# A change to a kernel

A Trainium2 kernel in Tile for eight cores. Each change is traced through the code before it is run; then its result is given, and at the end why.

## The inputs

From the reference program:

~~~python
kernel_name = 'mk_sandwich_d1_jaxref_r8_531cce'
~~~

The reference program's inputs, by name, type and shape, before any split over the cores:

~~~text
L0_attn_x: bfloat16 [4, 1024, 128]
L0_attn_wq: bfloat16 [128, 32]
L0_attn_bq: bfloat16 [32]
L0_attn_wqc: bfloat16 [32, 0]
L0_attn_bqc: bfloat16 [0]
L0_attn_wqr: bfloat16 [128, 128]
L0_attn_bqr: bfloat16 [128]
L0_attn_wkv: bfloat16 [128, 32]
L0_attn_bkv: bfloat16 [32]
L0_attn_wkr: bfloat16 [128, 128]
L0_attn_bkr: bfloat16 [128]
L0_attn_wkc: bfloat16 [32, 0]
L0_attn_bkc: bfloat16 [0]
L0_attn_wv: bfloat16 [32, 128]
L0_attn_bv: bfloat16 [128]
L0_attn_wo: bfloat16 [128, 128]
L0_attn_bo: bfloat16 [128]
L0_ffn_ln_scale: bfloat16 [128]
L0_ffn_ln_bias: bfloat16 [128]
L0_ffn_gate_w: bfloat16 [8, 128]
L0_ffn_Wg: bfloat16 [8, 128, 256]
L0_ffn_Wu: bfloat16 [8, 128, 256]
L0_ffn_Wd: bfloat16 [8, 256, 128]
L0_ffn_sWg: bfloat16 [128, 256]
L0_ffn_sWu: bfloat16 [128, 256]
L0_ffn_sWd: bfloat16 [256, 128]
~~~

## The kernel

This version passes the check below.

~~~python
import math
import numpy as np
import ml_dtypes
import concourse.bass as bass
import concourse.tile as tile
from concourse import mybir
F32 = mybir.dt.float32
BF16 = mybir.dt.bfloat16
ACT = mybir.ActivationFunctionType
ALU = mybir.AluOpType
NE = 8
SCALE = 1.0 / math.sqrt(8.0)
def input_shard_spec():
    return {"L0_attn_x": (("core_a", "core_b"), None, None)}
def _tables():
    inv = 1.0 / 10000.0 ** (np.arange(0, 128, 2, dtype=np.float32) / 128)
    ang = np.arange(1024, dtype=np.float32)[:, None] * inv[None, :]
    emb = np.concatenate([ang, ang], axis=-1)
    cos = np.cos(emb).T.astype(np.float32)
    sin = np.sin(emb).T.astype(np.float32)
    sin[:64] *= -1.0
    cs = np.stack([cos, sin], axis=1)
    own = cs.reshape(128, 2, 4, 128, 2)
    csk = cs.reshape(128, 2, 4, 256)
    csm = np.stack([np.concatenate([csk, own[..., h]], axis=3).transpose(0, 2, 1, 3)
                    for h in range(2)])
    i = np.arange(128)[:, None] % 64
    k = np.arange(128)[None, :]
    ml = np.stack([np.where((k - h + 1) // 2 - 1 == i, -30000.0, 0.0) for h in range(2)])
    mr = (i >= np.arange(64)[None, :]).astype(np.float32)
    dm = np.concatenate([ml, np.stack([mr, mr])], axis=2)
    bf = ml_dtypes.bfloat16
    return csm.astype(bf), dm.astype(bf)
def kernel(tc, ins, outs):
    nc = tc.nc
    out = outs[0]
    g = {k: ins["L0_" + k] for k in (
        "attn_x", "attn_wqr", "attn_bqr", "attn_wkv", "attn_bkv", "attn_wkr", "attn_bkr",
        "attn_wv", "attn_bv", "attn_wo", "attn_bo", "ffn_ln_scale", "ffn_ln_bias",
        "ffn_gate_w", "ffn_Wg", "ffn_Wu", "ffn_Wd", "ffn_sWg", "ffn_sWu", "ffn_sWd")}
    x = g["attn_x"]
    csm_np, dm_np = _tables()
    csm_d = nc.inline_tensor(csm_np, name="csm_tab")
    dm_d = nc.inline_tensor(dm_np, name="dm_tab")
    idb_d = nc.inline_tensor(np.eye(128).astype(ml_dtypes.bfloat16), name="idb_tab")
    idf_d = nc.inline_tensor(np.eye(128).astype(np.float32), name="idf_tab")
    pm = np.zeros((128, 8), np.float32)
    for p in range(128):
        pm[p, (p // 8) % 8] = 1.0
    pm_d = nc.inline_tensor(np.repeat(pm[:, :, None], 128, axis=2).astype(ml_dtypes.bfloat16), name="pm_tab")
    half = nc.sync.partition_id() % 2
    half_pe = nc.tensor.partition_id() % 2
    from contextlib import ExitStack
    with ExitStack() as es:
        cst = es.enter_context(tc.sbuf_pool(name="cst", bufs=1))
        wrk = es.enter_context(tc.sbuf_pool(name="wrk", bufs=2))
        hpool = es.enter_context(tc.sbuf_pool(name="hp", bufs=4))
        ppool = es.enter_context(tc.sbuf_pool(name="pp", bufs=8))
        big = es.enter_context(tc.psum_pool(name="big", bufs=2))
        accp = es.enter_context(tc.psum_pool(name="accp", bufs=1))
        gup = es.enter_context(tc.psum_pool(name="gup", bufs=2))
        sml = es.enter_context(tc.psum_pool(name="sml", bufs=1))
        def T(shape, dt, name):
            return cst.tile(shape, dt, name=name)
        xk = T([128, 8, 128], BF16, "xk")
        xr = x[0].rearrange("(j p) e -> p j e", p=128)
        idb = T([128, 128], BF16, "idb")
        wk = T([128, 192], BF16, "wk")
        wq = T([128, 192], BF16, "wq")
        csm = T([128, 4, 2, 384], BF16, "csm")
        brow = T([128, 4, 192], BF16, "brow")
        oneb = T([128, 256], BF16, "oneb")
        rowb = T([10, 128], BF16, "rowb")
        wkv = T([128, 128], BF16, "wkv")
        wv = T([128, 128], BF16, "wv")
        xo = T([128, 4, 128], BF16, "xo")
        dm = T([128, 192], BF16, "dm")
        pmk = T([128, 8, 128], BF16, "pmk")
        idf = T([128, 128], F32, "idf")
        wob = T([128, 128], BF16, "wob")
        bo1 = T([1, 128], BF16, "bo1")
        vz = T([128, 8, 4, 160], BF16, "vz")
        epsc = T([128, 1], F32, "epsc")
        dum = T([128, 1], F32, "dum")
        EN = mybir.EngineType
        ends = {}
        def later(inst, eng):
            tc.add_manual_dep(inst.ins, ends[eng].ins.name, NOSYNC, reason="after the head")
            return inst
        NOSYNC = mybir.DependencyInfo(mybir.DependencyClass.NoSync, mybir.DependencyReason.DATA)
        with tc.manual_schedule(engines={EN.DVE, EN.PE, EN.Activation, EN.Pool}):
            nc.vector.memset(epsc[:], 1e-5)
            nc.vector.memset(oneb[:], 1.0)
            nc.gpsimd.memset(brow[:].bitcast(F32), 0.0)
            nc.gpsimd.memset(wkv[:], 0.0)
            nc.gpsimd.memset(wv[:], 0.0)
            dps = sml.tile([128, 512], F32, name="dps", tag="sml")
            nc.tensor.matmul(dps[:, 0:128], lhsT=oneb[:, 0:128], rhs=oneb[:].rearrange("p (a w) -> p a w", a=2)[:, bass.ds(half_pe, 1), :], start=True, stop=True)
            for n in range(22):
                nc.tensor.matmul(dps[:, 0:256], lhsT=oneb[:, 0:128], rhs=oneb[:], start=True, stop=True)
            for j in range(8):
                nc.vector.memset(vz[:, j].bitcast(F32), 0.0)
            mhalf = T([128, 8], F32, "mhalf")
            nc.gpsimd.memset(mhalf[:], -0.5)
            nc.sync.dma_start(out=xk[:, 0:2, :], in_=xr[:, 0:2, :])
            nc.scalar.activation(dum[:], epsc[:], ACT.Gelu)
            nc.sync.dma_start(out=xk[:, 2:4, :], in_=xr[:, 2:4, :])
            nc.sync.dma_start(out=wk[:, 0:128], in_=g["attn_wkr"][:, :])
            nc.gpsimd.dma_start(out=brow[0:1, 0, 0:128], in_=g["attn_bkr"][:].unsqueeze(0))
            nc.gpsimd.dma_start(out=brow[0:1, 1, 0:128], in_=g["attn_bqr"][:].unsqueeze(0))
            nc.sync.dma_start(out=wq[:, 0:128], in_=g["attn_wqr"][:, :])
            nc.scalar.dma_start(out=xk[:, 4:8, :], in_=xr[:, 4:8, :])
            nc.scalar.dma_start(out=idb[:], in_=idb_d[:, :])
            nc.gpsimd.dma_start(out=brow[0:1, 2, 0:32], in_=g["attn_bkv"][:].unsqueeze(0))
            nc.gpsimd.dma_start(out=brow[0:1, 3, 0:128], in_=g["attn_bv"][:].unsqueeze(0))
            nc.sync.dma_start(out=csm[:, 0], in_=csm_d[bass.ds(half, 1), :, 0].squeeze(0))
            nc.scalar.dma_start(out=wkv[:, 0:32], in_=g["attn_wkv"][:, :])
            nc.sync.dma_start(out=csm[:, 1], in_=csm_d[bass.ds(half, 1), :, 1].squeeze(0))
            nc.sync.dma_start(out=wv[0:32, :], in_=g["attn_wv"][:, :])
            nc.sync.dma_start(out=pmk[:], in_=pm_d[:, :, :])
            nc.sync.dma_start(out=csm[:, 2:4], in_=csm_d[bass.ds(half, 1), :, 2:4].squeeze(0))
            nc.sync.dma_start(out=dm[:], in_=dm_d[bass.ds(half, 1), :, :].squeeze(0))
            nc.sync.dma_start(out=wob[:], in_=g["attn_wo"][:, :])
            nc.sync.dma_start(out=bo1[:], in_=g["attn_bo"][:].unsqueeze(0))
            nc.sync.dma_start(out=rowb[0:8, :], in_=g["ffn_gate_w"][:, :])
            nc.sync.dma_start(out=rowb[8:9, :], in_=g["ffn_ln_scale"][:].unsqueeze(0))
            nc.sync.dma_start(out=rowb[9:10, :], in_=g["ffn_ln_bias"][:].unsqueeze(0))
            nc.sync.dma_start(out=xo[:], in_=x[0].rearrange("(c p h) e -> h p c e", p=128, h=2)[bass.ds(half, 1)].squeeze(0))
            nc.sync.dma_start(out=idf[:], in_=idf_d[:, :])
            WG = T([128, 9, 256], BF16, "WG")
            WU = T([128, 9, 256], BF16, "WU")
            WD = T([128, 9, 2, 128], BF16, "WD")
            nc.sync.dma_start(out=WG[:, 8, :], in_=g["ffn_sWg"][:, :])
            nc.sync.dma_start(out=WU[:, 8, :], in_=g["ffn_sWu"][:, :])
            nc.sync.dma_start(out=WD[:, 8], in_=g["ffn_sWd"][:, :].rearrange("(i p) d -> p i d", p=128))
            nc.sync.dma_start(out=WG[:, 0:8, :], in_=g["ffn_Wg"].rearrange("n e i -> e n i"))
            nc.sync.dma_start(out=WU[:, 0:8, :], in_=g["ffn_Wu"].rearrange("n e i -> e n i"))
            for i in range(2):
                nc.sync.dma_start(out=WD[:, 0:8, i, :], in_=g["ffn_Wd"][:, 128 * i:128 * i + 128, :].rearrange("n p d -> p n d"))
            st = T([128, 8, 6], F32, "st")
            mv = T([128, 8, 2], F32, "mv")
            rs = T([128, 8], F32, "rs")
            sd = T([128, 8], F32, "sd")
            xn = T([128, 8, 128], BF16, "xn")
            xnT = T([128, 8, 128], BF16, "xnT")
            xnv = xnT[:].rearrange("p j (r h) -> p j h r", h=2)
            kq = T([128, 4, 384], BF16, "kq")
            qz = T([128, 8, 512], BF16, "qz")
            ckv = T([128, 1024], BF16, "ckv")
            gelus = []
            slow = [False]
            kqm = T([128, 3, 384], BF16, "kqm")
            kqx = T([128, 3], F32, "kqx")
            hb = T([128, 16], BF16, "hb")
            gflag = T([1, 1], mybir.dt.int32, "gflag")
            def bound():
                later(nc.vector.tensor_tensor(kqm[:, 0:2], kq[:, 0:2, :], kq[:, 2:4, :], ALU.max), "DVE")
                nc.vector.tensor_tensor(kqm[:, 2], kqm[:, 0], kqm[:, 1], ALU.max)
                nc.vector.reduce_max(kqx[:], kqm[:, 2].rearrange("p (n w) -> p n w", w=128), axis=mybir.AxisListType.X)
                later(nc.gpsimd.memset(hb[:], 0.0), "Pool")
                for i in range(2):
                    later(nc.gpsimd.tensor_copy(hb[64 * i:64 * i + 64, 8 * i:8 * i + 8], pmk[64 * i:64 * i + 64, :, 0]), "Pool")
                nc.vector.tensor_scalar(kqx[:], kqx[:], 1.0e15, 0.25, ALU.min, ALU.max)
                nc.gpsimd.tensor_tensor(yb[0][:, 128:130], kqx[:, 0:2], kqx[:, 2:3].to_broadcast([128, 2]), ALU.mult)
            def verdict():
                bd = sml.tile([16, 16], F32, name="bd", tag="sml")
                nc.tensor.matmul(bd[:], lhsT=hb[:], rhs=ev[0][:, :, 128:130], start=True, stop=True)
                over = wrk.tile([16, 16], F32, name="over")
                cnt = wrk.tile([16, 1], F32, name="cnt")
                nc.vector.tensor_scalar(over[:], bd[:], 60.0 * math.sqrt(8.0), None, ALU.is_gt)
                nc.vector.reduce_sum(cnt[:], over[:], axis=mybir.AxisListType.X)
                yield
                tot = sml.tile([1, 1], F32, name="tot", tag="sml")
                nc.tensor.matmul(tot[:], lhsT=cnt[:], rhs=ones[0:16, 0:1], start=True, stop=True)
                nc.vector.tensor_copy(gflag[:], tot[:])
                yield
            def st_stats(s):
                for j in (2 * s, 2 * s + 1):
                    nc.vector.bn_stats(st[:, j, :], xk[:, j, :])
                for j in (2 * s, 2 * s + 1):
                    nc.vector.bn_aggr(mv[:, j, :], st[:, j, :])
                sl = slice(2 * s, 2 * s + 2)
                nc.vector.tensor_scalar(sd[:, sl], mv[:, sl, 1], 1e-5, None, ALU.add)
                ends["Pool"] = nc.gpsimd.tensor_tensor(rs[:, sl], sd[:, sl], mhalf[:, 0:2], ALU.pow)
            tps = {}
            def st_norm(s):
                sl = slice(2 * s, 2 * s + 2)
                pool_, tag_ = ((gup, "gu"), (gup, "gu"), (accp, "acc"), (sml, "sml"))[s]
                tp = tps[s] = pool_.tile([128, 2, 128], BF16, name="tp", tag=tag_)
                for i in range(2):
                    j = 2 * s + i
                    nc.vector.tensor_scalar(xn[:, j, :], xk[:, j, :], mv[:, j, 0:1], rs[:, j:j + 1], ALU.subtract, ALU.mult)
                    nc.tensor.transpose(tp[:, i, :], xn[:, j, :], idb[:])
            Ms, bbs, vvs, ts = {}, {}, {}, {}
            def st_xnT(s):
                nc.scalar.copy(xnT[:, 2 * s:2 * s + 2, :], tps[s][:])
            def st_mm(s):
                bb = bbs[s] = gup.tile([128, 512], F32, name="bb", tag="gu")
                M = Ms[s] = big.tile([128, 2, 512], F32, name="M", tag="big")
                for i in (1, 0):
                    for (w_, n, c0, wd, rhs) in ((wk, 0, 0, 256, xnT[:, 2 * s:2 * s + 2, :]),
                                                 (wq, 1, 256, 128, xnv[:, 2 * s:2 * s + 2, bass.ds(half_pe, 1), :])):
                        o = bb[:, c0:c0 + wd] if i else M[:, 0, c0:c0 + wd]
                        nc.tensor.matmul(o, lhsT=w_[:, 64 * i:64 * i + 128], rhs=rhs, start=True, stop=False)
                        nc.tensor.matmul(o, lhsT=brow[:, n, 64 * i:64 * i + 128], rhs=oneb[:, 0:wd], start=False, stop=True)
                nc.tensor.matmul(M[:, 1, 0:256], lhsT=wkv[:], rhs=xnT[:, 2 * s:2 * s + 2, :], start=True, stop=False)
                nc.tensor.matmul(M[:, 1, 0:256], lhsT=brow[:, 2, 0:128], rhs=oneb[:], start=False, stop=True)
            def st_bt(s):
                bt = hpool.tile([128, 384], BF16, name="bt")
                t1 = hpool.tile([128, 384], BF16, name="t1")
                t2 = hpool.tile([128, 384], BF16, name="t2")
                ts[s] = t1, t2
                nc.scalar.copy(bt[:], bbs[s][:, 0:384])
                ts[s] += (bt,)
                if s < 3:
                    ends["Pool"] = nc.gpsimd.tensor_tensor(t2[:], bt[:], csm[:, s, 1, :], ALU.mult)
            def st_t1(s):
                nc.vector.tensor_tensor(ts[s][0][:], Ms[s][:, 0, 0:384], csm[:, s, 0, :], ALU.mult)
            def st_add(s):
                if s == 3:
                    nc.vector.tensor_tensor(ts[s][1][:], ts[s][2][:], csm[:, s, 1, :], ALU.mult)
                nc.vector.tensor_add(ts[s][0][:], ts[s][0][:], ts[s][1][:])
            def st_kq(s):
                gelus.append(nc.scalar.activation(kq[:, s, :], ts[s][0][:], ACT.Gelu))
            def st_ckv(s):
                gelus.append(nc.scalar.activation(ckv[:, 256 * s:256 * s + 256], Ms[s][:, 1, 0:256], ACT.Gelu))
            def st_qz(s):
                nc.vector.tensor_tensor(qz[:, :, 128 * s:128 * s + 128], kq[:, s, 256:384].unsqueeze(1).to_broadcast([128, 8, 128]), pmk[:], ALU.mult)
            def st_v(s):
                if s % 2 == 0:
                    pool_, tag_ = ((accp, "acc"), (sml, "sml"))[s // 2]
                    vvs[s] = pool_.tile([128, 2, 2, 128], F32, name="vv", tag=tag_)
                    vvs[s + 1] = vvs[s]
                for i in range(2):
                    j = 2 * s + i
                    ends["PE"] = nc.tensor.matmul(vvs[s][:, s % 2, i, :], lhsT=ckv[:, 128 * j:128 * j + 128], rhs=wv[:], start=True, stop=True)
            def st_vz(s):
                for i in range(2):
                    j = 2 * s + i
                    ends["DVE"] = nc.vector.tensor_copy(vz[:, j].rearrange("p r (m w) -> p r m w", w=40)[:, :, :, 0:8],
                                          vvs[s][:, s % 2, i, :].rearrange("p (r m d) -> p r m d", r=4, m=4))
            def fill(n, pool_=sml, tag_="sml"):
                d = pool_.tile([128, 512], F32, name="dps", tag=tag_)
                for _ in range(n):
                    nc.tensor.matmul(d[:, 0:256], lhsT=oneb[:, 0:128], rhs=oneb[:], start=True, stop=True)
            st_stats(0)
            nc.gpsimd.tensor_copy(wk[:, 128:192], wk[:, 0:64])
            nc.gpsimd.tensor_copy(brow[0:1, 0:2, 128:192], brow[0:1, 0:2, 0:64])
            st_stats(1)
            nc.gpsimd.tensor_copy(wq[:, 128:192], wq[:, 0:64])
            st_norm(0)
            st_xnT(0)
            fill(2)
            st_stats(2)
            st_norm(1)
            st_xnT(1)
            st_mm(0)
            st_stats(3)
            st_norm(2)
            st_bt(0)
            st_xnT(2)
            st_mm(1)
            st_norm(3)
            st_t1(0)
            st_bt(1)
            st_ckv(0)
            st_xnT(3)
            st_mm(2)
            st_t1(1)
            st_add(0)
            st_bt(2)
            st_kq(0)
            fill(4, accp, "acc")
            st_ckv(1)
            st_mm(3)
            st_t1(2)
            st_add(1)
            st_bt(3)
            st_kq(1)
            st_ckv(2)
            st_v(0)
            fill(4)
            st_t1(3)
            st_add(2)
            st_qz(0)
            st_kq(2)
            st_ckv(3)
            st_v(1)
            st_add(3)
            st_kq(3)
            st_v(2)
            st_v(3)
            fill(4, gup, "gu")
            st_vz(0)
            st_qz(1)
            st_vz(1)
            st_qz(2)
            st_qz(3)
            st_vz(2)
            st_vz(3)
        em = T([128, 4, 32], BF16, "em")
        ones = T([128, 128], F32, "ones")
        ebase = T([128, 16], F32, "ebase")
        gco = T([128, 8], F32, "gco")
        mr8 = T([128, 4, 8], F32, "mr8")
        later(nc.gpsimd.memset(em[:], 0.0), "Pool")
        for m in range(4):
            later(nc.gpsimd.memset(em[:, m, 8 * m:8 * m + 8], 1.0), "Pool")
        later(nc.gpsimd.memset(ones[:], 1.0), "Pool")
        later(nc.gpsimd.memset(ebase[:], math.e), "Pool")
        later(nc.gpsimd.memset(mr8[:], 3.0e38), "Pool")
        later(nc.gpsimd.memset(gco[:, 0:2], 1.0 + 1e-5), "Pool")
        later(nc.gpsimd.memset(gco[:, 2:8], 1e-5), "Pool")
        wst = T([128, 6], F32, "wst")
        wmv = T([128, 2], F32, "wmv")
        wo32 = T([128, 128], F32, "wo32")
        bo32 = T([1, 128], F32, "bo32")
        colb = T([128, 10], F32, "colb")
        gws = T([128, 8], F32, "gws")
        gwl = T([128, 8], F32, "gwl")
        gcb = T([128, 8], F32, "gcb")
        bst = T([1, 6], F32, "bst")
        bob = T([128, 128], F32, "bob")
        bmv = T([1, 2], F32, "bmv")
        bvc = T([128, 1], F32, "bvc")
        def consts():
            later(nc.vector.bn_stats(wst[:], wob[:]), "DVE")
            nc.vector.bn_aggr(wmv[:], wst[:])
            nc.vector.tensor_scalar(wo32[:], wob[:], wmv[:, 0:1], None, ALU.subtract)
            later(nc.vector.bn_stats(bst[:], bo1[:]), "DVE")
            nc.vector.bn_aggr(bmv[:], bst[:])
            nc.vector.tensor_scalar(bo32[:], bo1[:], bmv[:, 0:1], None, ALU.subtract)
            cb_ps = sml.tile([128, 10], BF16, name="cb_ps", tag="sml")
            pe(nc.tensor.transpose(cb_ps[:], rowb[:], idb[0:10, 0:10]))
            nc.vector.tensor_copy(colb[:], cb_ps[:])
            yield
            bc_ps = sml.tile([128, 1], F32, name="bc_ps", tag="sml")
            pe(nc.tensor.matmul(bc_ps[:], lhsT=brow[:, 3, 0:128], rhs=oneb[:, 0:1], start=True, stop=True))
            nc.vector.tensor_copy(bvc[:], bc_ps[:])
            yield
            bw_ps = sml.tile([1, 128], F32, name="bw_ps", tag="sml")
            pe(nc.tensor.matmul(bw_ps[:], lhsT=bvc[:], rhs=wo32[:], start=True, stop=True))
            nc.vector.tensor_add(bo32[:], bo32[:], bw_ps[:])
            yield
            bb_ps = sml.tile([128, 128], F32, name="bb_ps", tag="sml")
            pe(nc.tensor.matmul(bb_ps[:], lhsT=ones[0:1, :], rhs=bo32[:], start=True, stop=True))
            nc.vector.tensor_copy(bob[:], bb_ps[:])
            nc.vector.tensor_scalar(gws[:], colb[:, 0:8], colb[:, 8:9], None, ALU.mult)
            nc.vector.tensor_scalar(gwl[:], colb[:, 0:8], colb[:, 9:10], None, ALU.mult)
            gc_ps = sml.tile([128, 8], F32, name="gc_ps", tag="sml")
            yield
            pe(nc.tensor.matmul(gc_ps[:], lhsT=ones[:], rhs=gwl[:], start=True, stop=True))
            nc.vector.tensor_copy(gcb[:], gc_ps[:])
            yield
            bound()
        yb = [T([128, 130 if c == 0 else 128], BF16, f"yb{c}") for c in range(4)]
        ev = [T([128, 8, 130 if c == 0 else 128], BF16, f"ev{c}") for c in range(4)]
        ysl = T([128, 4, 128], BF16, "ysl")
        evs = T([128, 8, 512], BF16, "evs")
        ccs = ExitStack()
        es.callback(ccs.close)
        cc = ccs.enter_context(tc.collective(replica_groups=[list(range(8))], shared_outs=[e_[:] for e_ in ev], sems=4))
        ov = out.rearrange("b (c p h) e -> c p b h e", p=128, h=2)
        def share(c):
            inc = cc.remote_dma_broadcast_einops(ev[c][:], yb[c][:], remote_sem=cc.sems[c], repeat="R p f -> S p R f")
            cc.wait_inc(cc.sems[c], inc, acquire=[ev[c][:]])
            if c < 3:
                stores(c, ev[c][:, :, 0:128])
        def stores(c, src):
            sv = src.rearrange("p (b h) e -> p b h e", h=2)
            if c == 0 or slow[0] and c < 3:
                for h in range(2):
                    (nc.gpsimd if slow[0] else nc.sync).dma_start(out=ov[c, :, :, h], in_=sv[:, :, h])
            else:
                nc.sync.dma_start(out=ov[c], in_=sv)
        def groups_of(c):
            per_m = [[(m, j, 2 * c if j <= 2 * c else 2 * c + 1, 128 if j <= 2 * c else 64) for j in range(2 * c + 2)] for m in range(4)]
            if c == 0:
                gs = [per_m[0] + per_m[1], per_m[2] + per_m[3]]
            elif c == 1:
                gs = per_m
            elif c == 2:
                gs = []
                for h in range(2):
                    gs += [per_m[2 * h][0:4], per_m[2 * h + 1][0:4], per_m[2 * h][4:6] + per_m[2 * h + 1][4:6]]
            else:
                gs = []
                for m in range(4):
                    gs += [per_m[m][0:4], per_m[m][4:8]]
            res = []
            for gr in gs:
                o, lst = 0, []
                for (m, j, q0, w) in gr:
                    lst.append((m, j, q0, w, o))
                    o += w
                res.append((lst, o))
            return res
        def emit_scores(c, lst, W):
            Ps = []
            for rp in range(2):
                S = big.tile([128, 2, 512], F32, name="S", tag="big")
                P = ppool.tile([128, 2, 512], BF16, name="P")
                for (m, j, q0, w, off) in lst:
                    for i in range(2):
                        pe(nc.tensor.matmul(S[:, i, off:off + w],
                                            lhsT=kq[64 * i:64 * i + 64, j // 2, 128 * (j % 2):128 * (j % 2) + 128],
                                            rhs=qz[64 * i:64 * i + 64, 4 * rp + m, 64 * q0:64 * q0 + w], start=True, stop=(j < 2 * c),
                                            skip_group_check=True))
                    if j >= 2 * c:
                        for i in range(2):
                            pe(nc.tensor.matmul(S[:, i, off:off + 64], lhsT=dm[64 * i:64 * i + 64, 0:128], rhs=dm[64 * i:64 * i + 64, 128:192],
                                                start=False, stop=True, skip_group_check=True))
                exps.append(nc.scalar.activation(P[:, :, 0:W], S[:, :, 0:W], ACT.Exp, scale=SCALE))
                ei = exps[-1]
                if c == 0:
                    for gi_ in gelus:
                        tc.add_manual_dep(ei.ins, gi_.ins.name, mybir.DependencyInfo(mybir.DependencyClass.NoSync, mybir.DependencyReason.DATA),
                                          reason="table order")
                Ps.append(P)
                yield Ps
        accs, started = {}, {}
        last_pe = [None]
        exps = []
        pe_order = [True]
        def pe(inst):
            if pe_order[0]:
                if last_pe[0] is not None:
                    tc.add_manual_dep(inst.ins, last_pe[0].ins.name, NOSYNC, reason="PE order")
                last_pe[0] = inst
            return inst
        def emit_av(c, lst, Ps, last):
            if c not in accs:
                accs[c] = accp.tile([128, 2, 128], F32, name="acc", tag="acc")
                started[c] = [False] * 4
            acc = accs[c]
            for idx, (m, j, q0, w, off) in enumerate(lst):
                c0 = 64 * (q0 - 2 * c)
                for t in range(2):
                    for r in range(4):
                        lw = vz[:, j, r, 32 * m:32 * m + 32] if t == 0 else em[:, m, :]
                        pe(nc.tensor.matmul(acc[32 * r:32 * r + 32, t, c0:128], lhsT=lw, rhs=Ps[r % 2][:, r // 2, off:off + w],
                                            start=not started[c][r], stop=(last and idx == len(lst) - 1 and t == 1),
                                            skip_group_check=True))
                        started[c][r] = True
        def ln_stats(src, name, sqrt=False):
            s6 = wrk.tile([128, 6], F32, name=name + "s6")
            m2 = wrk.tile([128, 2], F32, name=name + "m2")
            v = wrk.tile([128, 1], F32, name=name + "v")
            r_ = wrk.tile([128, 1], F32, name=name + "r")
            nc.vector.bn_stats(s6[:], src)
            nc.vector.bn_aggr(m2[:], s6[:])
            if sqrt:
                nc.scalar.activation(v[:], m2[:, 1:2], ACT.Sqrt, bias=epsc[:])
                nc.vector.reciprocal(r_[:], v[:])
            else:
                nc.vector.tensor_scalar(v[:], m2[:, 1:2], 1e-5, None, ALU.add)
                nc.gpsimd.tensor_tensor(r_[:], v[:], mhalf[:, 0:1], ALU.pow)
            return m2, r_
        fs = {}
        work = []
        finals = []
        def front(c, src, f):
            m2, r_ = ln_stats(src, "a")
            yield
            x1 = f["x1"] = wrk.tile([128, 128], F32, name="x1")
            nc.vector.scalar_tensor_tensor(x1[:], in0=src, scalar=r_[:], in1=xo[:, c, :], op0=ALU.mult, op1=ALU.add)
            m1, r1 = ln_stats(x1[:], "b")
            yield
            xf = f["xf"] = wrk.tile([128, 128], F32, name="xf")
            (nc.gpsimd if c < 3 else nc.vector).tensor_scalar(xf[:], x1[:], m1[:, 0:1], r1[:], ALU.subtract, ALU.mult)
            rv = wrk.tile([128, 1], F32, name="rv")
            r2 = f["r2"] = wrk.tile([128, 1], F32, name="r2")
            nc.gpsimd.tensor_tensor(rv[:], r1[:], r1[:], ALU.mult)
            nc.gpsimd.tensor_tensor(rv[:], rv[:], m1[:, 1:2], ALU.mult)
            nc.gpsimd.tensor_scalar(rv[:], rv[:], 1.0, 1e-5, ALU.mult, ALU.add)
            nc.gpsimd.tensor_tensor(r2[:], rv[:], mhalf[:, 0:1], ALU.pow)
            yield
        def project(oT):
            a_ps = sml.tile([128, 128], F32, name="a_ps", tag="sml")
            pe(nc.tensor.matmul(a_ps[:], lhsT=oT[:], rhs=wo32[:], start=True, stop=True))
            a_sb = wrk.tile([128, 128], F32, name="a_sb")
            nc.vector.tensor_add(a_sb[:], a_ps[:], bob[:])
            return a_sb
        def logits(c, f):
            lt = f["lt"] = wrk.tile([128, 16], F32, name="lt")
            nc.vector.scalar_tensor_tensor(lt[:, 0:8], in0=f["lg_ps"][:], scalar=f["r2"][:], in1=gcb[:], op0=ALU.mult, op1=ALU.add)
            nc.vector.max(lt[:, 8:16], lt[:, 0:8])
        def select(c, f):
            nsel = wrk.tile([128, 8], F32, name="nsel")
            msel = f["msel"] = wrk.tile([128, 8], F32, name="msel")
            nc.vector.tensor_copy(mr8[:, c, 0:2], f["lt"][:, 8:10])
            nc.vector.match_replace(out=nsel[:], in_to_replace=mr8[:, c, :], in_values=f["lt"][:, 0:8], imm_value=3.0e38)
            nc.vector.tensor_scalar(msel[:], nsel[:], 3.0e38, None, ALU.is_equal)
        def weights(f, ex):
            w = wrk.tile([128, 8], F32, name="w")
            s2 = wrk.tile([128, 1], F32, name="s2")
            nc.vector.scalar_tensor_tensor(w[:], in0=ex[:, 8:16], scalar=1.0, in1=gco[:], op0=ALU.mult, op1=ALU.mult, accum_out=s2[:])
            nc.vector.reciprocal(s2[:], s2[:])
            nc.vector.scalar_tensor_tensor(w[:], in0=ex[:, 0:8], scalar=s2[:], in1=f["msel"][:], op0=ALU.mult, op1=ALU.mult)
            f["w"] = w
        def guarded():
            slow[0] = True
            del work[:], tq[:], hq[:], finals[:]
            neg = T([128, 256], F32, "neg")
            msk = T([128, 2, 128], mybir.dt.uint32, "msk")
            mps = gup.tile([128, 512], F32, name="mps", tag="gu")
            nc.vector.memset(neg[:], -1.0e37)
            nc.vector.memset(msk[0:64, 1, :], 1)
            nc.vector.memset(msk[64:128, 0, :], 0)
            for a in range(2):
                nc.tensor.matmul(mps[64 * a:64 * a + 64, 0:128], lhsT=dm[64 * a:64 * a + 64, 128:192], rhs=dm[64 * a:64 * a + 64, 0:128], start=True, stop=True)
                nc.vector.tensor_scalar(msk[64 * a:64 * a + 64, a, :], mps[64 * a:64 * a + 64, 0:128], -1.0, None, ALU.is_lt)
            for c in range(4):
                nk = 2 * c + 2
                op = sml.tile([128, 2, 128], F32, name="oa_s", tag="sml")
                for m in range(4):
                    for r in range(4):
                        i, m8 = r // 2, 4 * (r % 2) + m
                        S = big.tile([128, 1024], F32, name="S_s", tag="big")
                        for s in range(c + 1):
                            nc.tensor.matmul(S[:, 256 * s:256 * s + 256], lhsT=qz[64 * i:64 * i + 64, m8, 128 * c:128 * c + 128],
                                             rhs=kq[64 * i:64 * i + 64, s, 0:256], start=True, stop=True)
                        nc.vector.copy_predicated(S[:, 256 * c:256 * c + 256], msk[:].rearrange("p a k -> p (a k)"), neg[:])
                        mx = wrk.tile([128, 1], F32, name="mx_s")
                        nc.vector.reduce_max(mx[:], S[:, 0:128 * nk], axis=mybir.AxisListType.X)
                        nc.vector.tensor_scalar(mx[:], mx[:], -SCALE, None, ALU.mult)
                        Pq = wrk.tile([128, 1024], BF16, name="P_s")
                        nc.scalar.activation(Pq[:, 0:128 * nk], S[:, 0:128 * nk], ACT.Exp, scale=SCALE, bias=mx[:])
                        pt = gup.tile([128, 8, 128], BF16, name="pt_s", tag="gu")
                        for j in range(nk):
                            nc.tensor.transpose(pt[:, j, :], Pq[:, 128 * j:128 * j + 128], idb[:])
                        Pk = wrk.tile([128, 8, 128], BF16, name="Pk_s")
                        nc.scalar.copy(Pk[:, 0:nk], pt[:, 0:nk])
                        for t in range(2):
                            for j in range(nk):
                                lw = vz[:, j, r, 32 * m:32 * m + 32] if t == 0 else em[:, m, :]
                                nc.tensor.matmul(op[32 * r:32 * r + 32, t, :], lhsT=lw, rhs=Pk[:, j, :], start=(m == 0 and t == 0 and j == 0),
                                                 stop=(m == 3 and t == 1 and j == nk - 1), skip_group_check=True)
                oa = wrk.tile([128, 2, 128], F32, name="oa")
                nc.vector.tensor_copy(oa[:], op[:])
                for _ in chain(c, oa):
                    pass
                while work or tq or hq:
                    unit_experts()
                while finals:
                    step(finals)
            with tc.collective(replica_groups=[list(range(8))], shared_outs=[evs[:]], sems=1) as c2:
                inc = c2.remote_dma_broadcast_einops(evs[:], ysl[:].rearrange("p c e -> p (c e)"), remote_sem=c2.sems[0], repeat="R p f -> S p R f")
                c2.wait_inc(c2.sems[0], inc, acquire=[evs[:]])
            for c in range(3):
                stores(c, evs[:, :, 128 * c:128 * c + 128])
            nc.vector.tensor_copy(ev[3][:], evs[:, :, 384:512])
        def chain(c, oa):
            f = fs[c] = {}
            rden = wrk.tile([128, 128], F32, name="rden")
            oT = wrk.tile([128, 128], F32, name="oT")
            nc.vector.reciprocal(rden[:, 0:64], oa[:, 1, 0:64])
            yield
            yield
            nc.vector.reciprocal(rden[:, 64:128], oa[:, 1, 64:128])
            nc.gpsimd.tensor_mul(oT[:], oa[:, 0, :], rden[:])
            yield
            yield
            yield
            yield
            yield
            a_sb = project(oT)
            fr = front(c, a_sb[:], f)
            next(fr)
            yield
            yield
            next(fr)
            yield
            yield
            next(fr)
            yield
            yield
            yield
            yield
            yield
            yield
            xfp = sml.tile([128, 128], F32, name="xfp", tag="sml")
            pe(nc.tensor.transpose(xfp[:], f["xf"][:], idf[:]))
            xfT = wrk.tile([128, 128], F32, name="xfT")
            xfb = f["xfb"] = wrk.tile([128, 128], BF16, name="xfb")
            nc.vector.tensor_copy(xfT[:], xfp[:])
            nc.vector.tensor_copy(xfb[:], xfT[:])
            yield
            work.extend((c, e) for e in (8, 0, 1, 2, 3, 4, 5, 6, 7))
            f["fo"] = [wrk.tile([128, 128], F32, name=f"fo{n}") for n in range(2)]
            f["used"] = [False, False]
            yield
            lg_ps = f["lg_ps"] = sml.tile([128, 8], F32, name="lg_ps", tag="sml")
            pe(nc.tensor.matmul(lg_ps[:], lhsT=xfT[:], rhs=gws[:], start=True, stop=True))
            logits(c, f)
            nmx = wrk.tile([128, 1], F32, name="nmx")
            nc.vector.tensor_scalar(nmx[:], f["lt"][:, 8:9], -1.0, None, ALU.mult)
            select(c, f)
            yield
            ex = wrk.tile([128, 16], F32, name="ex")
            nc.scalar.activation(ex[:], f["lt"][:], ACT.Exp, bias=nmx[:])
            yield
            yield
            yield
            weights(f, ex)
            yield
        def add_y(f, n, e, y):
            fo, used = f["fo"][n], f["used"]
            if e == 8 and not pe_order[0]:
                nc.scalar.copy(fo[:], y)
            elif e == 8:
                nc.vector.tensor_copy(fo[:], y)
            elif not used[n] and not pe_order[0]:
                nc.scalar.activation(fo[:], y, ACT.Copy, scale=f["w"][:, e:e + 1])
            elif not used[n]:
                nc.vector.tensor_scalar(fo[:], y, f["w"][:, e:e + 1], None, ALU.mult)
            else:
                nc.vector.scalar_tensor_tensor(fo[:], in0=y, scalar=f["w"][:, e:e + 1], in1=fo[:], op0=ALU.mult, op1=ALU.add)
            used[n] = True
        def down(y, h_, e_, first=True, last=True):
            for i in range(2):
                pe(nc.tensor.matmul(y, lhsT=h_[:, 128 * i:128 * i + 128], rhs=WD[:, e_, i, :], start=(first and i == 0), stop=(last and i == 1)))
        def gate_up(o, c, e, xu=None):
            xb = fs[c]["xfb"][:]
            for k_, W_, x_ in ((0, WG, xb), (1, WU, xb if xu is None else xu)):
                for i in range(2):
                    pe(nc.tensor.matmul(o[:, 256 * k_ + 128 * i:256 * k_ + 128 * i + 128], lhsT=W_[:, e, 128 * i:128 * i + 128], rhs=x_,
                                        start=True, stop=True))
        def final(c):
            f = fs[c]
            fo = f["fo"][0]
            if f["used"][1]:
                nc.vector.tensor_add(fo[:], fo[:], f["fo"][1][:])
            m3, r3 = ln_stats(fo[:], "c", c == 3 and not slow[0])
            yield
            eng = nc.gpsimd if c < 3 else nc.vector
            eng.tensor_scalar(fo[:], fo[:], m3[:, 0:1], r3[:], ALU.subtract, ALU.mult)
            eng.tensor_add(ysl[:, c] if slow[0] else yb[c][:, 0:128], fo[:], f["x1"][:])
            if not slow[0]:
                share(c)
            yield
        tq, hq = [], []
        def unit_experts():
            new, y = None, None
            if work:
                c, e = work.pop(0)
                gu = gup.tile([128, 512], F32, name="gu", tag="gu")
                gate_up(gu, c, e)
                th = hpool.tile([128, 256], BF16, name="th")
                nc.scalar.activation(th[:], gu[:, 0:256], ACT.Tanh, scale=0.5)
                new = (c, e, gu, th)
            if hq:
                c2, e2, h2 = hq.pop(0)
                y = sml.tile([128, 128], F32, name="y1", tag="sml")
                down(y[:], h2, e2)
            if tq:
                product()
            if y is not None:
                add_y(fs[c2], 0, e2, y[:])
                if e2 == 7:
                    finals.append(final(c2))
            if new:
                tq.append(new)
        def product():
            c1, e1, gu1, th1 = tq.pop(0)
            h1 = hpool.tile([128, 256], BF16, name="h1")
            nc.vector.scalar_tensor_tensor(h1[:], in0=th1[:], scalar=1.0, in1=gu1[:, 0:256], op0=ALU.add, op1=ALU.mult)
            nc.vector.scalar_tensor_tensor(h1[:], in0=h1[:], scalar=0.5, in1=gu1[:, 256:512], op0=ALU.mult, op1=ALU.mult)
            hq.append((c1, e1, h1))
        def step(q):
            while q:
                try:
                    return next(q[0]) or 0
                except StopIteration:
                    q.pop(0)
            return 0
        sets = [(c, lst, W, gi == len(groups_of(c)) - 1) for c in range(4) for gi, (lst, W) in enumerate(groups_of(c))]
        cg = [consts()]
        avq = []
        cq = []
        def flush_av(u):
            if avq and (u is None or avq[0][0] <= u):
                _, c, lst, Ps, last = avq.pop(0)
                emit_av(c, lst, Ps, last)
                if last and c < 3:
                    oa = wrk.tile([128, 2, 128], F32, name="oa")
                    nc.vector.tensor_copy(oa[:], accs[c][:])
                    cq.append(chain(c, oa))
        EN = mybir.EngineType
        u = 0
        warmups = {1: 8, 2: 0, 3: 0}
        for (c, lst, W, lastg) in sets:
            for rp, Ps in enumerate(emit_scores(c, lst, W)):
                if u in warmups:
                    if u == 1:
                        wps = gup.tile([128, 512], F32, name="wps", tag="gu")
                    for _ in range(warmups[u]):
                        pe(nc.tensor.matmul(wps[:, 0:256], lhsT=oneb[:, 0:128], rhs=oneb[:], start=True, stop=True))
                flush_av(u)
                if u >= 3:
                    step(cg)
                step(cq)
                step(cq)
                unit_experts()
                step(finals)
                u += 1
            h = (len(lst) + 1) // 2
            avq.append((u + 1, c, lst[:h], Ps, False))
            avq.append((u + 2, c, lst[h:], Ps, lastg))
        while avq:
            flush_av(None)
        while cq:
            step(cq)
        pe_order[0] = False
        with tc.manual_schedule(engines={EN.DVE, EN.PE, EN.Activation, EN.Pool}):
            def tail_experts(c, items, slots, scaled=()):
                f = fs[c]
                pairs = [items[i:i + 2] for i in range(0, len(items), 2)]
                ys = []
                acc = None
                slots = list(slots)
                def new_y():
                    slots.append(slots.pop(0))
                    pool_, tag_ = slots[-1]
                    return pool_.tile([128, 2, 128], F32, name="y", tag=tag_)
                def load(pair):
                    gu = big.tile([128, 2, 512], F32, name="gu2", tag="big")
                    for _ in range(dummies[0]):
                        nc.tensor.matmul(gu[:, 0, :], lhsT=qz[:, 0, 0:128], rhs=qz[:, 1, :], start=True, stop=True)
                    for n, e in enumerate(pair):
                        gate_up(gu[:, n], c, e, f["xs"][:, scaled.index(e), :] if e in scaled else None)
                    th = hpool.tile([128, 2, 256], BF16, name="th2")
                    nc.scalar.activation(th[:, 0:len(pair)], gu[:, 0:len(pair), 0:256], ACT.Silu)
                    return pair, gu, th
                def sums():
                    for n, e, y in ys.pop(0):
                        add_y(f, n, e, y)
                nxt = load(pairs.pop(0)) if pairs else None
                yield
                mine = [h for h in hq if h[0] == c]
                if mine:
                    y = new_y()
                    for n, (_, e_, h_) in enumerate(mine):
                        down(y[:, n, :], h_, e_)
                    ys.append([(n, e_, y[:, n, :]) for n, (_, e_, h_) in enumerate(mine)])
                loaded = [nxt] if nxt else []
                if pairs:
                    loaded.append(load(pairs.pop(0)))
                while loaded:
                    pair, gu, th = loaded.pop(0)
                    n2 = len(pair)
                    h1 = hpool.tile([128, 2, 256], BF16, name="h2")
                    nc.vector.tensor_mul(h1[:, 0:n2], th[:, 0:n2], gu[:, 0:n2, 256:512])
                    plain = [(n, e) for n, e in enumerate(pair) if e not in scaled]
                    if plain:
                        y = new_y()
                    for n, e in plain:
                        down(y[:, n, :], h1[:, n], e)
                    for n, e in enumerate(pair):
                        if e in scaled:
                            if acc is None:
                                acc = new_y()
                            down(acc[:, 0, :], h1[:, n], e, e == scaled[0], e == scaled[-1])
                    while scaled and ys and "w" not in f:
                        yield True
                    early = bool(scaled and ys)
                    if early:
                        sums()
                    if pairs:
                        while set(scaled) & set(pairs[0]) and "xs" not in f:
                            yield True
                        loaded.append(load(pairs.pop(0)))
                    yield
                    while len(ys) == 1 and "w" not in f:
                        yield True
                    if ys and not early:
                        sums()
                        yield
                    if plain:
                        ys.append([(n, e, y[:, n, :]) for n, e in plain])
                while "w" not in f:
                    yield True
                while ys:
                    if len(ys) == 1 and len(ys[0]) == 1 and f["used"][1]:
                        nc.vector.tensor_add(f["fo"][0][:], f["fo"][0][:], f["fo"][1][:])
                        f["used"][1] = False
                    sums()
                if acc is not None:
                    nc.vector.tensor_add(f["fo"][0][:], f["fo"][0][:], f["fo"][1][:])
                    f["used"][1] = False
                    nc.vector.tensor_add(f["fo"][0][:], f["fo"][0][:], acc[:, 0, :])
                yield from final(c)
            def tail_chain(c, warm):
                f = fs[c] = {}
                rden = wrk.tile([128, 128], F32, name="rden")
                oT = wrk.tile([128, 128], F32, name="oT")
                oa = accs[c]
                nc.vector.reciprocal(rden[:, 0:64], oa[:, 1, 0:64])
                nc.vector.reciprocal(rden[:, 64:128], oa[:, 1, 64:128])
                nc.vector.tensor_mul(oT[:], oa[:, 0, :], rden[:])
                warm(3)
                a_ps = sml.tile([128, 128], F32, name="a_ps", tag="sml")
                nc.tensor.matmul(a_ps[:], lhsT=oT[:], rhs=wo32[:], start=True, stop=True)
                d = accp.tile([128, 512], F32, name="dps", tag="acc")
                keep.append(d)
                yield 1
                a_sb = wrk.tile([128, 128], F32, name="a_sb")
                nc.vector.tensor_add(a_sb[:], a_ps[:], bob[:])
                vd = verdict()
                for n, _ in enumerate(front(c, a_sb[:], f)):
                    if n < 2:
                        next(vd)
                        yield 2 if n == 0 else 1
                spin(8)
                xfp = sml.tile([128, 128], F32, name="xfp", tag="sml")
                nc.tensor.transpose(xfp[:], f["xf"][:], idf[:])
                spin(5)
                xfT = wrk.tile([128, 128], F32, name="xfT")
                xfb = f["xfb"] = wrk.tile([128, 128], BF16, name="xfb")
                nc.vector.tensor_copy(xfT[:], xfp[:])
                nc.scalar.copy(xfb[:], xfp[:])
                xft = wrk.tile([128, 128], BF16, name="xft")
                nc.scalar.copy(xft[:], f["xf"][:])
                f["fo"] = [wrk.tile([128, 128], F32, name=f"fo{n}") for n in range(2)]
                f["used"] = [False, False]
                lg_ps = f["lg_ps"] = sml.tile([128, 8], F32, name="lg_ps", tag="sml")
                nc.tensor.matmul(lg_ps[:], lhsT=xfT[:], rhs=gws[:], start=True, stop=True)
                last = tail_experts(c, [8, 0, 1, 2, 3, 4, 5, 6, 7], [(sml, "sml"), (gup, "gu")], up_scaled)
                next(last)
                yield 1
                eq.append(last)
                logits(c, f)
                ex = wrk.tile([128, 16], F32, name="ex")
                dl = wrk.tile([128, 8], F32, name="dl")
                nc.vector.tensor_scalar(dl[:], f["lt"][:, 0:8], f["lt"][:, 8:9], None, ALU.subtract)
                nc.gpsimd.tensor_tensor(ex[:, 0:8], ebase[:, 0:8], dl[:], ALU.pow)
                select(c, f)
                yield 2
                next(last)
                spin(3)
                nc.vector.max(ex[:, 8:16], ex[:, 0:8])
                weights(f, ex)
                dg = wrk.tile([128, len(up_scaled), 128], BF16, name="dg")
                xs = f["xs"] = wrk.tile([128, len(up_scaled), 128], BF16, name="xs")
                for n, e in enumerate(up_scaled):
                    if n < 2:
                        nc.scalar.activation(dg[:, n, :], idb[:], ACT.Copy, scale=f["w"][:, e:e + 1])
                    else:
                        nc.vector.tensor_scalar(dg[:, n, :], idb[:], f["w"][:, e:e + 1], None, ALU.mult)
                for n, e in enumerate(up_scaled):
                    nc.tensor.matmul(keep[0][:, 128 * n:128 * n + 128], lhsT=xft[:], rhs=dg[:, n, :], start=True, stop=True)
                nc.scalar.copy(xs[:].rearrange("p n t -> p (n t)"), keep[0][:, 0:128 * len(up_scaled)])
                next(last)
                next(last)
                yield 0
            keep = []
            up_scaled = (4, 5, 6, 7)
            def spin(n):
                for _ in range(2 * n):
                    nc.tensor.matmul(keep[0][:, 0:128], lhsT=oneb[:, 0:128], rhs=oneb[:, 0:128], start=True, stop=True)
            def warm(n):
                d = gup.tile([128, 512], F32, name="dps", tag="gu")
                for _ in range(n):
                    nc.tensor.matmul(d[:, 0:512], lhsT=qz[:, 0, 0:128], rhs=qz[:, 1, :], start=True, stop=True)
            left = [e for (c_, e) in work]
            while tq:
                product()
            dummies = [0]
            eq = finals + [tail_experts(2, left, [(gup, "gu"), (gup, "gu")])]
            def piece():
                for gen in list(eq):
                    try:
                        if not next(gen):
                            return gen
                    except StopIteration:
                        eq.remove(gen)
                return None
            next(eq[-1])
            for n in tail_chain(3, warm):
                for _ in range(n):
                    piece()
            dummies[0] = 0
            while eq:
                piece()
        ccs.close()
        fl = nc.values_load(gflag[0:1, 0:1], min_val=0, max_val=256, skip_runtime_bounds_check_because="a count of 256 comparisons")
        with tc.If(fl > 0, preferred_fallthrough_block=False):
            guarded()
        stores(3, ev[3][:])
~~~

## The check

Each version is built for the chip and then run in the instruction-level simulator with its race detector on. The run must end, and the outputs must be finite and agree with the reference within bounds. A version can fail by a data race, a semaphore race, a deadlock, NaN or inf, wrong values, a read of memory that it has not written, or a refusal by the build. The simulator fills memory that was never written with NaN and refuses most reads of bytes that still belong to an earlier tile. Tile gives a tile its slot at its first write; tiles of one tag take their slots in the order in which the code first writes them, while other ready work may be reordered; a deadlock over slots is found when the kernel is built.

## Change 1, to the kernel above

~~~diff
--- before.py
+++ after.py
@@ -761,9 +761,9 @@
                             if acc is None:
                                 acc = new_y()
                             down(acc[:, 0, :], h1[:, n], e, e == scaled[0], e == scaled[-1])
-                    while scaled and ys and "w" not in f:
+                    while c == 3 and ys and "w" not in f:
                         yield True
-                    early = bool(scaled and ys)
+                    early = c == 3 and bool(ys)
                     if early:
                         sums()
                     if pairs:
@@ -866,7 +866,7 @@
             while tq:
                 product()
             dummies = [0]
-            eq = finals + [tail_experts(2, left, [(gup, "gu"), (gup, "gu")])]
+            eq = finals + [tail_experts(2, left, [(gup, "gu"), (gup, "gu")], up_scaled)]
             def piece():
                 for gen in list(eq):
                     try:
@@ -875,10 +875,24 @@
                     except StopIteration:
                         eq.remove(gen)
                 return None
-            next(eq[-1])
+            f2 = fs[2]
+            xft2 = wrk.tile([128, 128], BF16, name="xft")
+            dg2 = wrk.tile([128, 4, 128], BF16, name="dg")
+            nc.gpsimd.tensor_copy(xft2[:], f2["xf"][:])
+            nc.gpsimd.tensor_tensor(dg2[:], idb[:].unsqueeze(1).to_broadcast([128, 4, 128]),
+                                    f2["w"][:, 4:8].unsqueeze(2).to_broadcast([128, 4, 128]), ALU.mult)
+            c2gen = eq[-1]
+            next(c2gen)
             for n in tail_chain(3, warm):
                 for _ in range(n):
                     piece()
+                if "xs" not in f2:
+                    xs2 = f2["xs"] = wrk.tile([128, 4, 128], BF16, name="xs")
+                    st2 = gup.tile([128, 512], F32, name="st2", tag="gu")
+                    for n_ in range(4):
+                        nc.tensor.matmul(st2[:, 128 * n_:128 * n_ + 128], lhsT=xft2[:], rhs=dg2[:, n_, :], start=True, stop=True)
+                    nc.scalar.copy(xs2[:].rearrange("p n t -> p (n t)"), st2[:])
+                    next(c2gen)
             dummies[0] = 0
             while eq:
                 piece()
~~~

### Trace

1. The diff, in order.
   - Hunk 1: in `tail_experts`, the wait loop and `early` test `c == 3` instead of `scaled`. This moves the point where `sums()` is emitted.
   - Hunk 2: chunk 2's generator gets `scaled=up_scaled`, that is (4, 5, 6, 7), still with slots `(gup,"gu"),(gup,"gu")`.
   - Hunk 3a: new `xft2` and `dg2` from `wrk` (SBUF, bufs 2), written by GpSimd from `f2["xf"]`, `idb` and `f2["w"]`.
   - Hunk 3b: inside the `tail_chain` loop, once, a new PSUM tile `st2` [128,512] F32 from `gup` tag "gu", four matmuls, a ScalarE copy to `xs2`, and one extra `next(c2gen)`.

2. Hunk 1 for chunk 3: `scaled` was non-empty only for chunk 3, so `c == 3` gives the same behaviour there. For chunk 2 `early` stays False, as before. Nothing changes by itself.

3. Which experts are in `left`? Sets per chunk are 2, 4, 6 and 8, so 20 sets and 40 units, u = 0..39. Set k's second half is flushed at u = 2k+4: chunk 0 (k=1) at u=6, chunk 1 (k=5) at 14, chunk 2 (k=11) at 26. A chain has 24 yields, and `work.extend` runs in its 19th call. With two steps per unit, chain 0 covers u=6..17 and extends at 15. Chain 1 covers 18..29 and extends at 27. Chain 2 starts at 30 and extends at 39. At u=39 `unit_experts` pops (2,8). So `left` is [0..7], with pairs [0,1], [2,3], [4,5], [6,7]. All four scaled experts are present and in order, so the start flag on expert 4 and the stop flag on expert 7 both occur.

4. Do `f2["w"]` and `f2["xf"]` exist at hunk 3a? `while cq: step(cq)` runs chain 2 to its end, which includes `weights(f, ex)`, and `front` wrote `xf` earlier. Both are written. The operands are SBUF only; the Trainium skill's PSUM page bars GpSimd from PSUM alone, and neither new GpSimd instruction names it. `xft`, `dg` and `xs` are already `wrk` names with the same shapes, so two buffers serve chunks 2 and 3 and SBUF does not grow.

5. What is in `hq`, `tq` and `finals`? Expert (1,7) is popped at u=35, multiplied at 36 and brought down at 37; `final(1)` ends by u=39. `tq` holds (2,8), and `while tq: product()` moves it to `hq`. Hence `finals` is empty and `eq = [c2gen]`. The first `next(c2gen)` emits `load([0,1])` and yields. Neither expert is scaled, so `xs` is not needed.

6. First trip of `tail_chain`. `warm(3)` takes one "gu" slot for `d`; it has only PE writers and no later reader, so it can be released. `keep[0]` takes the `accp` slot. Then `yield 1` leads to one `piece()`, which resumes `c2gen`:
   - `mine` has one entry, so `y = new_y()` gives a "gu" tile, here Y8, written by `down`; `ys = [[(0, 8, Y8)]]`.
   - `load([2,3])` is emitted, using `big`.
   - Pair [0,1] is taken: `h1`, then `new_y()` gives a second "gu" tile, here Y01, written by `down` for both experts.
   - `early` is False. `pairs[0]` is [4,5], it meets `scaled`, and `"xs" not in f` holds, so `yield True`.
   At this stop both "gu" slots hold Y8 and Y01. No instruction reading either has been emitted.

7. Could the `xs` wait spin without end in Python? `piece()` meets the true value, passes the only generator and returns None. The new block after the loop body then sets `f2["xs"]`, so tracing proceeds. That question closes.

8. The new block writes `st2 = gup.tile(..., tag="gu")` with `nc.tensor.matmul(st2[...], lhsT=xft2[:], rhs=dg2[:, n_, :], ...)`. `gup` has `bufs=2`, and tiles of a tag take slots in code order. The "gu" order is now `d`, Y8, Y01, `st2`. Who frees a slot for `st2`? Y8 is needed by `sums()`, whose entry is `add_y(f, 0, 8, Y8)`. With `pe_order[0]` False and e == 8 that is `nc.scalar.copy(fo[:], y)` on ScalarE. Y01's readers come later still, after `ys.append`.

9. Where is that ScalarE copy emitted? After the block's `nc.scalar.copy(xs2..., st2[:])`, `next(c2gen)` emits `load([4,5])` with its Silu and stops at the plain `yield` after the load. Only a later resume reaches `if ys and not early: sums()`. ScalarE order is thus: copy `xs2` from `st2`, Silu for [4,5], then copy `fo` from Y8.

10. Can ScalarE run Y8's copy sooner? The section is `tc.manual_schedule(engines={EN.DVE, EN.PE, EN.Activation, EN.Pool})`, so both PE and Activation keep the written order, and the Trainium skill's TensorE page's queue descriptions (strict FIFO for ScalarE, in-order MATMULs) offer no overtaking. The cycle is:
   - the `st2` matmul waits for Y8's slot;
   - Y8's slot waits for the ScalarE copy into `fo`;
   - that copy stands behind the `xs2` copy on ScalarE;
   - the `xs2` copy waits for the `st2` matmul.
   Y01 offers no way out: its `add_y` readers update or follow the chunk's `fo` sums and are emitted even later.

11. Did the earlier version meet three live "gu" tiles here? There, after Y8 and Y01, the resume emitted `sums()` for Y8 before the next `new_y()`, so the third tile had its release ahead of it on ScalarE. The new tile stands before that read, which is the difference.

12. Remaining places. `acc` for chunk 2 also comes from `new_y()` in "gu", adding a long-lived tile in that tag; it lies after the cycle. `down` into `acc[:, 0, :]` starts at expert 4 and stops at 7, as found in step 3. The unscaled pairs still go through `add_y`, so values would be consistent if the run got there.

13. Forecast: the operands, names and weights of the new path hold up, and no unwritten read was found. The certain fault, met on every schedule, is the slot cycle over tag "gu" between `st2` and Y8, closed by the fixed ScalarE order. It should appear when the kernel is scheduled, as a deadlock.

Verdict before the run: it deadlocks (chance of passing: 4 in 100).

### Result

The version deadlocked.

~~~text
concourse.bass_interp.DeadlockException: Deadlock detected!
Tile st2_2230 (needed by I-2231, InstMatmult from kernel.py::893) is waiting for a slot of tag 'gu' of pool 'gup' (bufs=2); all of that tag's slots are held by y_2208, y_2224.
If the tiles on a line above must be live at the same time, raise bufs= for their tag or give some of them another tag.
Core 0, ins I-2232, InstMatmult from kernel.py::893 deadlocked waiting for instruction I-2231, InstMatmult from kernel.py::893 to start in instruction I-2232
Core 0, ins I-2233, InstMatmult from kernel.py::893 deadlocked waiting for instruction I-2232, InstMatmult from kernel.py::893 to start in instruction I-2233
Core 0, ins I-2235, InstTensorCopy from kernel.py::894 deadlocked waiting for instruction I-2233, InstMatmult from kernel.py::893 to complete in instruction I-2235
Core 0, ins I-2235, InstTensorCopy from kernel.py::894 deadlocked waiting for instruction I-2231, InstMatmult from kernel.py::893 to complete in instruction I-2235
Core 0, ins I-2235, InstTensorCopy from kernel.py::894 deadlocked waiting for instruction I-2234, InstMatmult 
~~~

## Trying a fix

Steps 8 to 10 found this fault. The message's st2_2230 is the staging tile of line 893, and y_2208 and y_2224 are likely Y8 and Y01 holding both `gu` slots. The message is cut inside its I-2235 lines. The staging needs a bank outside `gup`; `keep[0]`, already allocated, supplies one.

~~~diff
--- before.py
+++ after.py
@@ -889,8 +889,7 @@
                 if "xs" not in f2:
                     xs2 = f2["xs"] = wrk.tile([128, 4, 128], BF16, name="xs")
-                    st2 = gup.tile([128, 512], F32, name="st2", tag="gu")
                     for n_ in range(4):
-                        nc.tensor.matmul(st2[:, 128 * n_:128 * n_ + 128], lhsT=xft2[:], rhs=dg2[:, n_, :], start=True, stop=True)
-                    nc.scalar.copy(xs2[:].rearrange("p n t -> p (n t)"), st2[:])
+                        nc.tensor.matmul(keep[0][:, 128 * n_:128 * n_ + 128], lhsT=xft2[:], rhs=dg2[:, n_, :], start=True, stop=True)
+                    nc.scalar.copy(xs2[:].rearrange("p n t -> p (n t)"), keep[0][:, 0:512])
                     next(c2gen)
             dummies[0] = 0
~~~

`keep[0]` waits only for the DVE reads of `accs[3]`, which stand earlier, and the later `spin` merely waits for the copy into `xs2`. Chunk 2's `acc` asks for `gu` after Y01's sums and is read before chunk 3's `acc` asks, so two slots suffice. PSUM stays at eight banks. The remaining risk is a hidden second fault in chunk 2's scaled path, such as rounding or an interleaving of `big` loads; the recounted order shows none. Chance of passing: 85 in 100.

The patched version passed the check.

The pass confirms that the build completes and the values hold with the staging in `keep[0]`; it does not show each later wait, and the patched version was not run on a chip. The patch cures the fault and keeps all of the change. The wait of `spin(8)` for the copy into `xs2` adds no new order: the up matmuls of `load([4,5])` read `xs2` and already stand ahead of `spin(8)` in PE's written order. The printed code shows no other place to mend.

## Why change 1 failed

The rule that decides the case is that when all slots of a tag are held, a tile may ask for one only if the last use that frees a slot is not ordered behind it. It comes from a tile holding its slot until its last use, joined to the written engine order under `manual_schedule`. Before the change, the next request for a "gu" tile after Y01 came from `c2gen` itself, after it had emitted the `sums()` for expert 8. In the change, the block outside `c2gen` asks for `st2` before that `sums()`.

On a chip. The build stops while the instructions are being ordered, so no program exists and nothing reaches a chip.

The trace in hindsight. The forecast before the run was right. Steps 6, 8 and 9 decided it, and the recounts in step 3 hold: 20 sets, 40 units, 24 yields, `left` equal to [0..7].

Step 6 is false in "`keep[0]` takes the `accp` slot": nothing has written that tile at that point, and a slot comes with the first write. In the failing version that write is `spin(8)`; in the patched version it is the staging matmuls. The finding does not depend on it. Step 1's "This moves the point where `sums()` is emitted" is also false of hunk 1, as step 2 shows: with `c == 3` the point stays where it was for both chunks.

Step 10 infers that `manual_schedule` keeps ScalarE's written order; the printed code does not define it, and the reported deadlock fits. The queue descriptions it cites do not carry the step: a hardware queue does not settle the order in which a scheduler places instructions. The patched version keeps step 12's `acc` tile in "gu" and passes, so that doubt closes.

To carry over. When a generator pauses for a value that outside code will supply, count the slots its unread tiles hold at that pause, and check that the supplying code, ahead of their readers in a fixed engine order, needs no more slots of that tag than the others can give it.
